# A change to a kernel

A Trainium2 kernel in raw Bass. Each change is traced through the code before it is run; then its result is given, and at the end why.

## The inputs

From the reference program:

~~~python
kernel_name = 'mk_adj_resnorm_d4_adj_64_3a7f29'
~~~

The reference program's inputs, by name, type and shape:

~~~text
x: float32 [3327, 64]
adj: float32 [3327, 3327]
L0_gnn_W: float32 [2, 128, 64]
L1_gnn_t: float32 [1]
L2_gnn_weight: float32 [64, 64]
L2_gnn_bias: float32 [64]
L3_gnn_W: float32 [64, 64]
L3_gnn_Theta: float32 [64, 64]
L3_gnn_Wq: float32 [64, 64]
L3_gnn_bq: float32 [64]
L3_gnn_Wv: float32 [64, 64]
L3_gnn_bv: float32 [64]
~~~

## The kernel

This version passes the check below. Parts that the changes do not touch are left out, as marked.

~~~python
from contextlib import ExitStack
import concourse.bass as bass
import numpy as np
from concourse import mybir
F32 = mybir.dt.float32
BF16 = mybir.dt.bfloat16
I16 = mybir.dt.int16
I8 = mybir.dt.int8
ALU = mybir.AluOpType
ACT = mybir.ActivationFunctionType
X = mybir.AxisListType.X
RMAX = bass.bass_isa.ReduceOp.max
RADD = bass.bass_isa.ReduceOp.add
N = 3327
D = 64
P = 128
NB = (N + P - 1) // P
NP = NB * P
HALF = NP // 2
HB = NB // 2
RING = 4
BANK = 512
HALF_CHUNKS = [(o, min(BANK, HALF - o)) for o in range(0, HALF, BANK)]
QUART = HALF // 2
QUART_CHUNKS = [(o, min(BANK, QUART - o)) for o in range(0, QUART, BANK)]
PIECE = 9 * P
PIECES = [(o, min(PIECE, NP - o)) for o in range(0, NP, PIECE)]
ROW_CHUNKS = [(o, min(BANK, NP - o)) for o in range(0, NP, BANK)]
LO, HI = slice(0, D), slice(D, P)
LN_EPS = 1e-5
HUGE = 1e30
NEIGHBOURS = 100
DECAY_SHIFT = 27
MARK = 1 << 14
THETA0, THETA_MAX, LAM = 0.000244, 0.0003, 0.1
WEIGHTS = ["w0_agg", "w0_self", "w1_agg", "w1_self", "decay_w", "hyper_w", "theta", "value_w", "query_w", "query_w2"]
PASSES = [("hop0", NB), ("hop1", NB), ("ode", NB), ("decay0", NB), ("decay1", NB)]
for _it in range(2):
    PASSES += [(f"{s}{_it}", NB) for s in ("edge", "att", "cos", "down", "up")]
BASE = {}
_n = 0
# ... lines 42 to 44 left out
AGGS = ["hop0", "hop1", "ode", "decay", "edge0", "down0", "up0", "edge1", "down1", "up1"]
PRODUCTS = ["att0", "cos0", "att1", "cos1"]
def thresholds(it):
    base = THETA0 + (1.0 - np.exp(-LAM * it)) * (THETA_MAX - THETA0)
    return float(base), float(min(base, 0.8)), float(min(base, 0.7))
def build_program(nc, adj, adj_t, x_nodes, x_feat, weights, rows, bq, consts, decay_consts, x_kept, out):
    ctx = ExitStack()
    with ctx:
        def sb(name, cols, dt):
            return ctx.enter_context(nc.sbuf_tensor(name, [P, cols], dt))
        def sem(name):
            return ctx.enter_context(nc.semaphore(name))
# ... lines 57 to 60 left out
        pairs = sb("pairs", 2 * NP, F32)
# ... lines 62 to 71 left out
        def work(words):
            a = arena[:, off[0]:off[0] + words]
            off[0] += words
            return a
# ... lines 76 to 97 left out
        W = {n: wt[:, i * D:(i + 1) * D] for i, n in enumerate(WEIGHTS)}
# ... lines 99 to 121 left out
        ps = ctx.enter_context(nc.psum_tensor("ps", [P, 8 * BANK], F32))
        def bank(b, cols=BANK, at=0):
            return ps[:, b * BANK + at:b * BANK + at + cols]
        def by_half(t):
            return t.rearrange("p (h b d) -> p h b d", h=2, d=D)
        def node_psum(first):
            v = ps[:, first * BANK:(first + 4) * BANK].rearrange("p (h n) -> p h n", h=2)
            return v[:, :, 0:HB * D].rearrange("p h (b d) -> p h b d", d=D)
        def halves_psum():
            return ps[:, :].rearrange("p (h n) -> p h n", h=2)[:, :, 0:HALF]
        def two(t):
            return t.rearrange("p (h n) -> p h n", h=2)
        def per_node(t):
            return t.unsqueeze(2).to_broadcast([P, NB, D])
        def per_node4(t):
            return t.rearrange("p (h b) -> p h b", h=2).unsqueeze(3).to_broadcast([P, 2, HB, D])
        def per_feature4(t):
            return t.unsqueeze(1).unsqueeze(1).to_broadcast([P, 2, HB, D])
        def stacked(t):
            return t.rearrange("p (b c d) -> p b c d", c=2, d=D)
        def blocks3(t):
            return t.rearrange("p (b d) -> p b d", d=D)
# ... lines 144 to 193 left out
        negcut_ready = sem("negcut_ready")
        pruned = sem("pruned")
        product_free = sem("product_free")
        colsum_psum = sem("colsum_psum")
# ... lines 198 to 217 left out
        def each_block(eng, body):
            head = NB % RING
            for k in range(head):
                body(k, 0)
            with eng.Fori(0, NB // RING) as i:
                for k in range(head, head + RING):
                    body(k, i)
        def landed(eng, name, k, i):
            n = BASE[name] + k
            eng.wait_ge(slot_loaded[n % RING], (n // RING + i + 1) * 16)
            return slots[n % RING]
        def slot_of(name, k):
            return slots[(BASE[name] + k) % RING]
        @block.sync
        def _(sp):
# ... lines 233 to 238 left out
            sp.dma_start(rest[:, 0:2 * P], decay_consts).then_inc(const_loaded, 16)
            def stream(name, source, quarter=None):
                def load(k, i):
                    n = BASE[name] + k
                    row = i * (RING * P) + k * P if quarter is None else i * (-RING * P) + (NB - 1 - k) * P
                    row = row if isinstance(row, int) else sp.snap(row)
                    sp.wait_ge(block_done, i * RING + (n + 1))
                    slot = slots[n % RING]
                    if quarter is None:
                        src, dst = source[bass.ds(row, P), :], slot[:, :]
                    else:
                        src = source[bass.ds(row, P), :].rearrange("p (h n) -> p h n", h=2)
                        src = src[:, :, quarter * QUART:(quarter + 1) * QUART]
                        dst = slot[:, 0:2 * QUART].rearrange("p (h n) -> p h n", h=2)
# ... lines 253 to 259 left out
            for it in range(2):
# ... lines 261 to 267 left out
                stream(f"att{it}", adj)
                stream(f"cos{it}", adj)
                stream(f"down{it}", adj)
                if it == 1:
# ... lines 272 to 278 left out
        def _(pool):
# ... lines 280 to 284 left out
            def feed(name, source):
                def copy(k, i):
                    pool.wait_ge(block_done, i * RING + (BASE[name] + k + RING - 1))
                    pool.tensor_copy(stat[:, k % 2 * D:(k % 2 + 1) * D],
                                     source[:, bass.ds(i * (RING * D) + k * D, D)]).then_inc(stat_ready, 1)
                each_block(pool, copy)
            def feed_decay(q):
                def copy(k, i):
                    pool.wait_ge(decay_used, i * RING + (q * NB + k + 3))
                    pool.tensor_copy(stat3[k % 2], support3[:, bass.ds(i * (-RING * 3 * D) + (NB - 1 - k) * 3 * D, 3 * D)])\
                        .then_inc(stat_ready, 1)
                each_block(pool, copy)
            def node_softmax(r):
                pool.wait_ge(part_max, r + 1)
                pool.partition_all_reduce(tiny["gmax"][:, :], tiny["pmax"][:, :], P, RMAX).then_inc(all_max, 1)
                pool.wait_ge(part_sum, r + 1)
                pool.partition_all_reduce(tiny["gsum"][:, :], tiny["psum_"][:, :], P, RADD).then_inc(all_sum, 1)
# ... lines 302 to 320 left out
        def _(pe):
# ... lines 322 to 331 left out
            def mm(o, l, r, start=True, stop=True):
                return pe.matmul(o, l, r, start=start, stop=stop, skip_group_check=True)
            def aggregate(name, pruned_base=None):
                def step(k, i):
                    if pruned_base is None:
                        slot = landed(pe, name, k, i)
                    else:
                        slot = slot_of(name, k)
                        pe.wait_ge(pruned, i * RING + (pruned_base + k + 1))
                    pe.wait_ge(stat_ready, i * RING + (stats_before[name] + k + 1))
                    s = stat[:, k % 2 * D:(k % 2 + 1) * D]
# ... lines 343 to 347 left out
                each_block(pe, step)
            def fold(e, right, first=4, also=None):
                pe.wait_ge(evac_act, e + 1)
                pe.wait_ge(evac_dve, e + 1)
                return to_nodes(agg_f, right, first, also)
            def to_nodes(left, right, first, also=None):
                for b in range(HB):
                    for h in range(2):
                        o = bank(first + 2 * h, at=b * D, cols=D)
                        last = mm(o, left[h * D:(h + 1) * D, b * P:(b + 1) * P], right[h * D:(h + 1) * D, :])
                        if also is not None:
                            last = mm(o, xt[h * D:(h + 1) * D, b * P:(b + 1) * P], also[h * D:(h + 1) * D, :],
                                      start=False)
                return last
            def to_features(source, first):
                for b in range(HB):
                    for h in range(2):
                        last = mm(ps[h * D:(h + 1) * D, first * BANK + b * P:first * BANK + (b + 1) * P],
                                  source[:, (h * HB + b) * D:(h * HB + b + 1) * D], ident)
                return last
            def on_both_partition_halves(left, right, h, first):
                for o, w in HALF_CHUNKS:
                    last = mm(bank(first, w, o), left[h * D:(h + 1) * D, :], right[h * D:(h + 1) * D, o:o + w])
                return last
            def to_stack(source, first):
                dst = ps[:, first * BANK:(first + 4) * BANK].bitcast(BF16)
                for b in range(NB):
                    last = pe.transpose(dst[:, b * P:(b + 1) * P], source[:, b * P:(b + 1) * P], ident_b[:, :])
                return last
            def features_round(r):
                pe.wait_ge(x_ready, r)
                to_features(cur[:, :], 0).then_inc(xt_psum, 1)
# ... lines 380 to 393 left out
            for q in range(2):
# ... lines 395 to 397 left out
                for b in range(4):
                    mm(bank(b), start_bits, ones_b[:, :])
                for b in (4 + 2 * q, 5 + 2 * q):
                    mm(bank(b), zeros_b[:, :], ones_b[:, :])
                def marks(k):
                    return nbr[(2 * q + k) % 4]
                def own_bits(k, i, c, q=q, marks=marks):
                    if c == 0:
                        pe.wait_ge(block_done, i * RING + (BASE[f"decay{q}"] + k + 1 + RING))
                    o, w = QUART_CHUNKS[c]
                    for s in range(2):
                        mm(bank(2 * s + c, w), tri, marks(k)[:, s * QUART + o:s * QUART + o + w], start=False)\
                            .then_inc(tri_done, 1)
                def step(k, i, last_block=False, q=q, marks=marks, own_bits=own_bits):
                    dw = decay[k % 2].bitcast(BF16)
                    for c, (o, w) in enumerate(QUART_CHUNKS):
                        pe.wait_ge(relu_act, i * (2 * RING) + (2 * (q * NB + k) + c + 1))
                        pe.wait_ge(relu_dve, i * (2 * RING) + (2 * (q * NB + k) + c + 1))
                        if not last_block:
                            for s in range(2):
                                mm(bank(2 * s + c, w), rest_tri, marks(k)[:, s * QUART + o:s * QUART + o + w],
                                   start=False)
                            own_bits(k + 1, i, c)
                        if c == 0:
                            pe.wait_ge(stat_ready, i * RING + (stats_before["decay"] + q * NB + k + 1))
                        for part in range(3):
                            for s in range(2):
                                last = mm(ps[s * D:(s + 1) * D, (4 + 2 * q + c) * BANK:(4 + 2 * q + c) * BANK + w],
                                          stat3[k % 2][:, part * D:(part + 1) * D],
                                          dw[:, s * QUART + o:s * QUART + o + w], start=False)
                    last.then_inc(decay_used, 1)
                for c in range(2):
                    own_bits(0, 0, c)
                with pe.Fori(0, NB // RING) as i:
                    for k in range(RING):
                        step(k, i)
                step(NB - 2, 0)
                step(NB - 1, 0, last_block=True)
            fold(3, twice[:, 0:D], first=0).then_inc(folded, 1)
            def product(name, left12, left13):
                g = PRODUCTS.index(name)
                sums = name.startswith("att")
                for b in (6, 7):
                    mm(bank(b), zeros_b[:, :], ones_b[:, :])
                def piece(k, i, c):
                    at = i * (RING * P) + k * P
                    o, w = PIECES[c]
                    buf = (k + c) % 2
                    pe.wait_ge(piece_read, i * (RING * 3) + ((g * NB + k) * 3 + c + 1))
                    for n, (left, right) in enumerate(((left12, right12), (left12, right21), (left13, right31))):
                        for s in range(0, w, BANK):
                            v = min(BANK, w - s)
                            last = mm(bank(3 * buf, v, s), left[:, bass.ds(at, P)], right[:, o + s:o + s + v],
                                      start=n == 0)
                    last.then_inc(piece_ready, 1)
                def columns(k, i):
                    if sums:
                        pe.wait_ge(rz_ready, i * RING + (g // 2 * NB + k + 1))
                        moving, s = prod[k % 2], rz32[:, k % 2 * 32:(k % 2 + 1) * 32]
                    else:
                        pe.wait_ge(pruned, i * RING + (g // 2 * 2 * NB + k + 1))
                        moving, s = slot_of(name, k), ones32[:, :]
                    for c, (o, w) in enumerate(ROW_CHUNKS):
                        r = c % 4
                        w = min(w, N - o)
                        last = mm(ps[32 * r:32 * r + 32, (6 + c // 4) * BANK:(6 + c // 4) * BANK + w], s,
                                  moving[:, o:o + w], start=False)
                    last.then_inc(product_free if sums else block_done, 1)
                    return last
                for k in range(2):
                    for c in range(3):
                        piece(k, 0, c)
                if sums:
                    with pe.Fori(0, NB // RING) as i:
                        for k in range(2, 2 + RING):
                            piece(k, i, 0)
                            columns(k - 2, i)
                            piece(k, i, 1)
                            piece(k, i, 2)
                else:
                    def block(k, i, last_block=False):
                        piece(k, i, 1)
                        piece(k, i, 2)
                        if not last_block:
                            piece(k + 1, i, 0)
                        columns(k - 2, i)
                    piece(2, 0, 0)
                    with pe.Fori(0, NB // RING - 1) as i:
                        for k in range(2, 2 + RING):
                            block(k, i)
                    for k in range(NB - RING, NB):
                        block(k, 0, last_block=k == NB - 1)
                columns(NB - 2, 0)
                columns(NB - 1, 0)
                mm(bank(0, 1), zeros_b[:, :], ones_b[:, 0:1]).then_inc(colsum_psum, 1)
                pe.wait_ge(colsum_sbuf, g + 1)
                for t in range(8):
                    last = pe.transpose(ps[:, t * P:(t + 1) * P], col_rows[:, t * P:(t + 1) * P], ident)
                last.then_inc(colsum_t, 1)
            for it in range(2):
                features_round(4 + it)
                pe.wait_ge(xt_act, 3 + it)
                pe.wait_ge(xt_dve, 3 + it)
                query = wt[:, WEIGHTS.index("query_w") * D:(WEIGHTS.index("query_w") + 2) * D]
                to_nodes(xt, W["value_w"], 0).then_inc(value_psum, 1)
                on_both_partition_halves(query, xt, 0, 4).then_inc(query_half, 1)
                pe.wait_ge(value_ready, it + 1)
                on_both_partition_halves(query, xt, 1, 0).then_inc(query_half, 1)
                pe.wait_ge(query_f32, 2 * it + 1)
                to_nodes(xt, W["hyper_w"], 4).then_inc(proj_psum, 1)
                pe.wait_ge(query_f32, 2 * it + 2)
                aggregate(f"edge{it}")
                pe.wait_ge(evac_act, 5 + 3 * it)
                pe.wait_ge(evac_dve, 5 + 3 * it)
                pe.wait_ge(proj_read, it + 1)
                for h in range(2):
                    last = on_both_partition_halves(twice, agg_f, h, 4 * h)
                last.then_inc(dup_psum, 1)
                pe.wait_ge(cut_ready, 2 * it + 2)
                product(f"att{it}", query12, query13)
                pe.wait_ge(hat_parts, 3 * it + 2)
                to_stack(hat12, 0).then_inc(hat_psum, 1)
                pe.wait_ge(hat_stacked, 2 * it + 1)
                to_stack(hat21, 4).then_inc(hat_psum, 1)
                pe.wait_ge(hat_parts, 3 * it + 3)
                pe.wait_ge(hat_dve, 2 * it + 1)
                to_stack(hat31, 0).then_inc(hat_psum, 1)
                pe.wait_ge(hat_stacked, 2 * it + 2)
                pe.wait_ge(hat_act, 2 * it + 1)
                to_stack(hat13, 4).then_inc(hat_psum, 1)
                pe.wait_ge(hat_dve, 2 * it + 2)
                pe.wait_ge(hat_act, 2 * it + 2)
                product(f"cos{it}", right12, cos13)
                aggregate(f"down{it}", pruned_base=(2 * it + 1) * NB)
                fold(5 + 3 * it, twice[:, 0:D]).then_inc(folded, 1)
                name = f"up{it}"
                pe.wait_ge(up_ready, it + 1)
                def turn(k, i, c, it=it):
                    o, w = HALF_CHUNKS[c]
                    if c == 0:
                        pe.wait_ge(col_ready, i * RING + (it * NB + k + 1))
                    pe.wait_ge(up_pruned, i * (4 * RING) + (4 * (it * NB + k) + c + 1))
                    for h in range(2):
                        for t in range(0, w, P):
                            last = mm(bank(4 + 2 * (c % 2) + h, P, t),
                                      sign_cols[k % 2][:, h * HALF + o + t:h * HALF + o + t + P], ident_b[:, :])
                    last.then_inc(signs_t, 1)
                def gather(k, i, c, it=it, name=name):
                    o, w = HALF_CHUNKS[c]
                    slot = slot_of(name, k)
                    pe.wait_ge(up_pruned, i * (4 * RING) + (4 * (it * NB + k) + c + 3))
                    if c == 0:
                        pe.wait_ge(stat_ready, i * RING + (stats_before[name] + k + 1))
                    for h in range(2):
                        last = mm(ps[h * D:(h + 1) * D, o:o + w], stat[:, k % 2 * D:(k % 2 + 1) * D],
                                  slot[:, h * HALF + o:h * HALF + o + w], start=k == 0)
                    if c == 3:
                        last.then_inc(block_done, 1)
                def up_step(k, i):
                    turn(k, i, 0)
                    if k > 0:
                        gather(k - 1, i, 3)
                    for c in range(1, 4):
                        turn(k, i, c)
                        gather(k, i, c - 1)
                each_block(pe, up_step)
                gather(NB % RING - 1 + RING, NB // RING - 1, 3)
                fold(6 + 3 * it, W["theta"]).then_inc(folded, 1)
        @block.scalar
        def _(act):
            def evac(n_done, e):
                act.wait_ge(block_done, RING + n_done)
                act.activation(agg_f[:, 0:2 * BANK], ps[:, 0:2 * BANK], ACT.Copy).then_inc(evac_act, 1)
            def features(r):
                act.wait_ge(xt_psum, r + 1)
                act.activation(xt[:, 0:2 * BANK], ps[:, 0:2 * BANK], ACT.Copy).then_inc(xt_act, 1)
            def root(dst, src, ready, n, done, bias=0.0):
                act.wait_ge(ready, n)
                act.activation(dst, src, ACT.Sqrt, bias=bias).then_inc(done, 1)
            lns = [0]
            def layernorm_root():
                lns[0] += 1
                root(small["var"][:, :], small["mean"][:, :], ln_var, lns[0], ln_sd, bias=eps_t[:, 0:1])
# ... lines 581 to 593 left out
                def relu(k, i, q=q):
                    act.wait_ge(decay_used, i * RING + (q * NB + k + 3))
                    for c, (o, w) in enumerate(QUART_CHUNKS):
                        act.wait_ge(tri_done, i * (4 * RING) + (4 * (q * NB + k) + 2 * c + 1))
                        dst = decay[k % 2].bitcast(I16)[:, o:o + w]
                        act.activation(dst, bank(c, w), ACT.Relu).then_inc(relu_act, 1)
# ... lines 600 to 603 left out
            def first_parts(n, stacks):
                act.wait_ge(cut_act, n)
                for dst, side in stacks:
                    last = act.activation(dst[side, :], part1[side, :], ACT.Copy)
                last.then_inc(stack_act, 1)
            for it in range(2):
                features(2 + it)
                act.wait_ge(parts, it + 1)
                for h in range(2):
                    act.wait_ge(query_half, 2 * it + h + 1)
                    act.activation(full[:, h * HALF:(h + 1) * HALF], bank(4 - 4 * h, HALF), ACT.Identity,
                                   bias=tiny["query_shift"][:, :], scale=D ** -0.5).then_inc(query_f32, 1)
                act.wait_ge(query_f32, 2 * it + 2)
                act.activation(part1, full, ACT.Copy).then_inc(cut_act, 1)
# ... lines 618 to 625 left out
                def exps(k, i, g):
                    act.wait_ge(negmax_ready, i * RING + (g * NB + k + 1))
                    act.activation(prod[k % 2][:, 0:N], prod[k % 2][:, 0:N], ACT.Exp, bias=negmax[:, k % 2:k % 2 + 1],
                                   accum_out=rowsum[:, k % 2:k % 2 + 1]).then_inc(exp_done, 1)
                each_block(act, lambda k, i: exps(k, i, 2 * it))
                def node_exp(r):
                    act.wait_ge(soft_bias, r + 1)
                    act.activation(small["node_e"][:, :], small["node_z"][:, :], ACT.Exp, bias=tiny["ngmax"][:, :],
                                   accum_out=tiny["psum_"][:, :]).then_inc(part_sum, 1)
                node_exp(2 * it)
                def place(dst, src):
                    return act.activation(dst, src, ACT.Copy)
# ... lines 638 to 648 left out
                def exp_and_sign(k, i):
                    g = 2 * it + 1
                    exps(k, i, g)
                    act.wait_ge(negcut_ready, i * RING + (it * NB + k + 1))
                    at = i * (RING * NP) + k * NP
                    act.activation(signs[:, bass.ds(at, N)], prod[k % 2][:, 0:N], ACT.Sign,
                                   bias=negcut[:, k % 2:k % 2 + 1]).then_inc(product_free, 1)
                act.wait_ge(hat_psum, 4 * it + 4)
# ... lines 657 to 661 left out
                def columns(k, i):
                    act.wait_ge(signs_t, i * (4 * RING) + (4 * (it * NB + k) + 4))
                    at = i * (RING * P) + k * P
                    dst = sign_cols[k % 2].rearrange("p (b n) -> p b n", b=NB)
                    act.activation(dst, signs3[:, :, bass.ds(at, P)], ACT.Copy).then_inc(col_ready, 1)
                each_block(act, columns)
                evac(BASE[f"up{it}"] + NB, 6 + 3 * it)
# ... lines 669 to 671 left out
        def _(dve):
            links = [0]
            def link(ins):
                links[0] += 1
                ins.then_inc(dve_chain, 1)
                dve.wait_ge(dve_chain, links[0])
            def evac(n_done, cols=HALF - 2 * BANK):
                dve.wait_ge(block_done, RING + n_done)
                dve.tensor_copy(agg_f[:, 2 * BANK:HALF], ps[:, 2 * BANK:HALF]).then_inc(evac_dve, 1)
            def features(r):
                dve.wait_ge(xt_psum, r + 1)
                dve.tensor_copy(xt[:, 2 * BANK:HALF], ps[:, 2 * BANK:HALF]).then_inc(xt_dve, 1)
            lns = [0]
            def layernorm():
                s, q = blocks3(scr_a), blocks3(scr_b)
                mean = small["mean"]
                link(dve.tensor_reduce(mean[:, :], s, axis=X, op=ALU.add))
                link(dve.tensor_scalar(mean[:, :], mean[:, :], 1.0 / D, None, ALU.mult))
                link(dve.tensor_tensor(s, s, per_node(mean[:, :]), ALU.subtract))
                link(dve.tensor_tensor(q, s, s, ALU.mult))
                link(dve.tensor_reduce(mean[:, :], q, axis=X, op=ALU.add))
                dve.tensor_scalar(mean[:, :], mean[:, :], 1.0 / D, None, ALU.mult).then_inc(ln_var, 1)
                lns[0] += 1
                dve.wait_ge(ln_sd, lns[0])
                link(dve.reciprocal(small["var"][:, :], small["var"][:, :]))
                return dve.tensor_tensor(blocks3(cur[:, :]), s, per_node(small["var"][:, :]), ALU.mult)
            dve.wait_ge(const_loaded, 7 * 16)
            dve.tensor_copy(ident_b[:, :], ident).then_inc(consts_cast, 1)
            dve.tensor_copy(tri, rest[:, 0:P]).then_inc(consts_cast, 1)
            dve.tensor_copy(rest_tri, rest[:, P:2 * P]).then_inc(consts_cast, 1)
            evac(BASE["hop1"])
            features(0)
            evac(BASE["ode"])
            dve.wait_ge(tanh_done, 1)
            link(dve.tensor_tensor(scr_a, scr_a, xw[:, :], ALU.add))
            layernorm().then_inc(x_ready, 1)
            evac(BASE["decay0"])
            dve.wait_ge(folded, 3)
            dve.wait_ge(x_ready, 2)
            link(dve.tensor_tensor(by_half(scr_b), node_psum(4), by_half(cur[:, :]), ALU.mult))
            link(dve.tensor_reduce(small["mean"][:, :], blocks3(scr_b), axis=X, op=ALU.add))
            link(dve.tensor_scalar(small["mean"][:, :], small["mean"][:, :], 0.01, None, ALU.mult))
            link(dve.tensor_scalar(scr_a, cur[:, :], -0.1, 1.0, ALU.mult, ALU.add))
            link(dve.tensor_tensor(blocks3(scr_a), blocks3(scr_a), per_node(small["mean"][:, :]), ALU.subtract))
            link(dve.tensor_tensor(scr_a, scr_a, cur[:, :], ALU.add))
            layernorm().then_inc(x_ready, 1)
            features(1)
            dve.wait_ge(support_psum, 1)
            sup = support3.rearrange("p (b c d) -> p b c d", c=3, d=D)
            link(dve.tensor_scalar(by_half(scr_a), node_psum(4), float(1 << DECAY_SHIFT), None, ALU.mult))
            link(dve.tensor_copy(sup[:, :, 0], blocks3(scr_a)))
            link(dve.tensor_tensor(blocks3(scr_a), blocks3(scr_a), sup[:, :, 0], ALU.subtract))
            link(dve.tensor_copy(sup[:, :, 1], blocks3(scr_a)))
            dve.tensor_tensor(sup[:, :, 2], blocks3(scr_a), sup[:, :, 1], ALU.subtract).then_inc(support_ready, 1)
            for q in range(2):
                def mask_of(k, i, q=q):
                    slot = landed(dve, f"decay{q}", k, i)
                    dve.wait_ge(decay_used, i * RING + (q * NB + k + 1))
                    dve.tensor_scalar(nbr[(2 * q + k) % 4], slot[:, 0:2 * QUART], 0.0, None, ALU.not_equal)\
                        .then_inc(block_done, 1)
                def relu(k, i, q=q):
                    for c, (o, w) in enumerate(QUART_CHUNKS):
                        dve.wait_ge(tri_done, i * (4 * RING) + (4 * (q * NB + k) + 2 * c + 2))
                        dst = decay[k % 2].bitcast(I16)[:, QUART + o:QUART + o + w]
                        dve.tensor_scalar(dst, bank(2 + c, w), 0.0, None, ALU.max).then_inc(relu_dve, 1)
                mask_of(0, 0)
                mask_of(1, 0)
                with dve.Fori(0, NB // RING) as i:
                    for k in range(RING):
                        dve.wait_ge(decay_used, i * RING + (q * NB + k + 3))
                        relu(k, i)
                        mask_of(k + 2, i)
                for k in (NB - 2, NB - 1):
                    dve.wait_ge(decay_used, q * NB + k + 3)
                    relu(k, 0)
            dve.wait_ge(decay_used, 4 + 2 * NB)
            dve.tensor_copy(agg_f[:, QUART:HALF], bank(6, QUART)).then_inc(evac_dve, 1)
            dve.wait_ge(folded, 4)
            link(dve.tensor_tensor(by_half(scr_a), node_psum(0), by_half(cur[:, :]), ALU.add))
            link(dve.tensor_tensor(by_half(scr_a), by_half(scr_a), per_feature4(decay_bias), ALU.add))
            link(layernorm())
            dve.tensor_scalar(cur[:, (NB - 1) * D:NB * D], cur[:, (NB - 1) * D:NB * D], real[:, NB - 1:NB], None,
                              ALU.mult).then_inc(x_ready, 1)
            def cut_parts(source, as_halves, stacks, n):
                dve.wait_ge(cut_act, n)
                shape = two if as_halves else (lambda t: t)
                link(dve.tensor_tensor(shape(rest), source, shape(part1), ALU.subtract))
                link(dve.tensor_copy(part2, rest))
                link(dve.tensor_tensor(part3, rest, part2, ALU.subtract))
                dve.wait_ge(stack_act, n)
                for dst, side, src in stacks:
                    last = dve.tensor_copy(dst[side, :], src[side, :])
                last.then_inc(cut_ready, 1)
            def product_piece(name, k, i, c):
                g = PRODUCTS.index(name)
                if c == 0:
                    landed(dve, name, k, i)
                    dve.wait_ge(product_free, i * RING + (g * NB + k + 1))
                o, w = PIECES[c]
                w = min(w, N - o)
                dve.wait_ge(piece_ready, i * (3 * RING) + ((g * NB + k) * 3 + c + 1))
                dve.memset(gates[:, 3 * (k % 2) + c:3 * (k % 2) + c + 1], 0.0)
                dve.tensor_tensor_reduce(out=prod[k % 2][:, o:o + w], in0=bank(3 * ((k + c) % 2), w),
                                         in1=slot_of(name, k)[:, o:o + w], scale=1.0, scalar=-3.0e38, op0=ALU.mult,
                                         op1=ALU.max, accum_out=max3[:, 3 * (k % 2) + c:3 * (k % 2) + c + 1])\
                    .then_inc(piece_read, 1)
            def product_max(name, k, i):
                g = PRODUCTS.index(name)
                dve.wait_ge(piece_read, i * (3 * RING) + ((g * NB + k) * 3 + 3 + 2))
                one = slice(k % 2, k % 2 + 1)
                red = dve.tensor_reduce(rowmax[:, one], max3[:, 3 * (k % 2):3 * (k % 2) + 3], axis=X, op=ALU.max)
                if name.startswith("att"):
                    red.then_inc(block_done, 1)
                    dve.wait_ge(block_done, i * RING + (BASE[name] + k + 1 + RING))
                else:
                    red.then_inc(rowmax_done, 1)
                    dve.wait_ge(rowmax_done, i * RING + (g // 2 * NB + k + 1))
                dve.tensor_scalar(negmax[:, one], rowmax[:, one], -1.0, None, ALU.mult).then_inc(negmax_ready, 1)
            def product_pass(name, after):
                for c in range(3):
                    product_piece(name, 0, 0, c)
                product_max(name, 0, 0)
                def block(k, i):
                    product_piece(name, k, i, 0)
                    product_piece(name, k, i, 1)
                    after(k - 1, i)
                    product_piece(name, k, i, 2)
                    product_max(name, k, i)
                block(1, 0)
                with dve.Fori(0, NB // RING) as i:
                    for k in range(2, 2 + RING):
                        block(k, i)
                after(NB - 1, 0)
            def column_sums(g, dst):
                dve.wait_ge(colsum_psum, g + 1)
                dve.tensor_copy(col_rows, ps[:, 6 * BANK:8 * BANK]).then_inc(colsum_sbuf, 1)
                dve.wait_ge(colsum_t, g + 1)
                for h, rows_, cols in ((0, (0, 4), 4), (1, (0, 2), 4), (1, (2, 3), 2)):
                    v = bank(h).rearrange("p (s r z) -> p r s z", r=4, z=32)[:, rows_[0]:rows_[1], 0:cols, 0]
                    at = 16 * h + 4 * rows_[0]
                    o = dst[:, at:at + (rows_[1] - rows_[0]) * cols].rearrange("p (r s) -> p r s", s=cols)
                    last = dve.tensor_copy(o, v)
                return last
            def node_softmax(r, threshold, dst):
                dve.tensor_reduce(tiny["pmax"][:, :], small["node_z"][:, :], axis=X, op=ALU.max).then_inc(part_max, 1)
                dve.wait_ge(all_max, r + 1)
                dve.tensor_scalar(tiny["ngmax"][:, :], tiny["gmax"][:, :], -1.0, None, ALU.mult).then_inc(soft_bias, 1)
                dve.wait_ge(all_sum, r + 1)
                link(dve.tensor_scalar(tiny["thr"][:, :], tiny["gsum"][:, :], threshold, None, ALU.mult))
                link(dve.tensor_scalar(dst, small["node_e"][:, :], tiny["thr"][:, :], None, ALU.is_ge))
            for it in range(2):
                th_comp, th_edge, th_node = thresholds(it)
                S = {n: t[:, :] for n, t in small.items()}
                features(2 + it)
                dve.tensor_scalar(tiny["query_shift"][:, :], query_bias, D ** -0.5, None, ALU.mult).then_inc(parts, 1)
                dve.wait_ge(value_psum, it + 1)
                dve.tensor_tensor(by_half(scr_a), node_psum(0), per_feature4(value_bias), ALU.add).then_inc(value_ready, 1)
                dve.wait_ge(proj_psum, it + 1)
                dve.tensor_copy(by_half(xw[:, :]), node_psum(4)).then_inc(proj_read, 1)
                dve.wait_ge(proj_read, it + 1)
                link(dve.tensor_tensor(scr_b, xw[:, :], xw[:, :], ALU.mult))
                link(dve.tensor_reduce(S["imp"], blocks3(scr_b), axis=X, op=ALU.add))
                dve.tensor_scalar(S["imp"], S["imp"], 1e-16, None, ALU.max).then_inc(struct_sq, 1)
                link(dve.tensor_tensor(scr_b, cur[:, :], cur[:, :], ALU.mult))
                link(dve.tensor_reduce(S["rnorm"], blocks3(scr_b), axis=X, op=ALU.add))
                dve.tensor_scalar(S["rnorm"], S["rnorm"], 1e-16, None, ALU.max).then_inc(norm_sq, 1)
                cut_parts(full, False, ((query12, HI, part2), (query13, HI, part3)), 2 * it + 1)
                dve.wait_ge(norm_rt, it + 1)
                link(dve.tensor_scalar(S["rnorm"], S["norm"], 1e-8, None, ALU.max))
                link(dve.reciprocal(S["rnorm"], S["rnorm"]))
                evac(BASE[f"att{it}"])
                dve.wait_ge(dup_psum, it + 1)
                cut_parts(halves_psum(), True, ((right12, HI, part2), (right21, LO, part2), (right31, LO, part3)),
                          2 * it + 2)
                def weigh(k, i):
                    dve.wait_ge(exp_done, i * RING + (2 * it * NB + k + 1))
                    dve.reciprocal(rowmax[:, k % 2:k % 2 + 1], rowsum[:, k % 2:k % 2 + 1]).then_inc(rz_done, 1)
                    dve.wait_ge(rz_done, i * RING + (it * NB + k + 1))
                    dve.tensor_scalar(rz32[:, k % 2 * 32:(k % 2 + 1) * 32], ones32[:, :], rowmax[:, k % 2:k % 2 + 1],
                                      real[:, bass.ds(i * RING + k, 1)], ALU.mult, ALU.mult).then_inc(rz_ready, 1)
                product_pass(f"att{it}", weigh)
                link(column_sums(2 * it, S["colsum"]))
                dve.wait_ge(struct_done, it + 1)
                link(dve.tensor_scalar(S["imp"], S["structural"], 0.5, None, ALU.mult))
                link(dve.scalar_tensor_tensor(out=S["imp"], in0=S["colsum"], scalar=0.5 / N, in1=S["imp"],
                                              op0=ALU.mult, op1=ALU.add))
                link(dve.tensor_tensor(S["imp"], S["imp"], real, ALU.mult))
                link(dve.tensor_tensor(S["node_z"], S["imp"], not_real, ALU.add))
                node_softmax(2 * it, th_comp, S["comp"])
                link(dve.tensor_scalar(S["blocked"], S["comp"], -HUGE, HUGE, ALU.mult, ALU.add))
                if it == 0:
                    dve.wait_ge(kept_read, 1)
                link(dve.tensor_tensor(S["rnorm"], S["rnorm"], S["comp"], ALU.mult))
                link(dve.tensor_tensor(blocks3(scr_a), blocks3(cur[:, :]), per_node(S["rnorm"]), ALU.mult))
                for n, (dst, part) in enumerate(((hat12, 0), (hat12, 1), (hat31, 0))):
                    here = stacked(dst)[:, :, part]
                    if n < 2:
                        dve.tensor_copy(here, blocks3(scr_a)).then_inc(hat_parts, 1)
                        dve.wait_ge(hat_parts, 3 * it + n + 1)
                        if n == 0:
                            link(dve.tensor_tensor(blocks3(scr_a), blocks3(scr_a), here, ALU.subtract))
                    else:
                        dve.tensor_tensor(here, blocks3(scr_a), stacked(hat12)[:, :, 1], ALU.subtract)\
                            .then_inc(hat_parts, 1)
                for n, dst in ((1, right12), (3, right31)):
                    dve.wait_ge(hat_psum, 4 * it + n)
                    dve.tensor_copy(dst[:, :], ps[:, 0:4 * BANK].bitcast(BF16)[:, 0:NP]).then_inc(hat_dve, 1)
                def prune(k, i):
                    dve.wait_ge(exp_done, i * RING + ((2 * it + 1) * NB + k + 1))
                    one = slice(k % 2, k % 2 + 1)
                    at = bass.ds(i * RING + k, 1)
                    dve.scalar_tensor_tensor(out=cut[:, one], in0=rowsum[:, one], scalar=th_edge,
                                             in1=S["blocked"][:, at], op0=ALU.mult, op1=ALU.add).then_inc(cut_done, 1)
                    dve.wait_ge(cut_done, i * RING + (it * NB + k + 1))
                    dve.tensor_scalar(negcut[:, one], cut[:, one], -1.0, None, ALU.mult).then_inc(negcut_ready, 1)
                    slot = slot_of(f"cos{it}", k)
                    dve.scalar_tensor_tensor(out=slot[:, 0:N], in0=prod[k % 2][:, 0:N], scalar=cut[:, one],
                                             in1=slot[:, 0:N], op0=ALU.is_ge, op1=ALU.mult,
                                             accum_out=S["conn"][:, at]).then_inc(pruned, 1)
                product_pass(f"cos{it}", prune)
                link(dve.memset(signs3[:, :, N:NP], 0))
                link(column_sums(2 * it + 1, S["edeg"]))
                link(dve.tensor_scalar(S["edeg"], S["edeg"], 1e-6, None, ALU.max))
                link(dve.reciprocal(S["edeg"], S["edeg"]))
                link(dve.tensor_tensor(S["imp"], S["conn"], S["norm"], ALU.mult))
                link(dve.tensor_tensor(S["imp"], S["imp"], real, ALU.mult))
                link(dve.tensor_tensor(S["node_z"], S["imp"], not_real, ALU.add))
                node_softmax(2 * it + 1, th_node, S["imp"])
                link(dve.scalar_tensor_tensor(out=S["imp"], in0=S["conn"], scalar=0.0, in1=S["imp"],
                                              op0=ALU.is_gt, op1=ALU.mult))
                link(dve.tensor_tensor(S["imp"], S["imp"], S["comp"], ALU.mult))
                dve.tensor_scalar(S["node_z"], S["conn"], 1e-6, None, ALU.max).then_inc(deg_sq, 1)
                dve.wait_ge(deg_rt, it + 1)
                link(dve.reciprocal(S["dv"], S["dv"]))
                link(dve.tensor_tensor(S["imp"], S["imp"], S["dv"], ALU.mult))
                dve.tensor_tensor(blocks3(cur[:, :]), blocks3(xw[:, :]), per_node(S["imp"]), ALU.mult)\
                    .then_inc(down_ready, 1)
                def down(k, i):
                    slot = landed(dve, f"down{it}", k, i)
                    at = i * (RING * NP) + k * NP
                    dve.scalar_tensor_tensor(out=slot[:, 0:N], in0=signs[:, bass.ds(at, N)], scalar=0.0,
                                             in1=slot[:, 0:N], op0=ALU.is_ge, op1=ALU.mult).then_inc(pruned, 1)
                each_block(dve, down)
                evac(BASE[f"up{it}"])
                dve.wait_ge(folded, 5 + 2 * it)
                dve.tensor_tensor(by_half(cur[:, :]), node_psum(4), per_node4(S["edeg"]), ALU.mult).then_inc(up_ready, 1)
                def up(k, i):
                    slot = landed(dve, f"up{it}", k, i)
                    v = slot[:, :].rearrange("p (h n) -> p h n", h=2)
                    for c, (o, w) in enumerate(HALF_CHUNKS):
                        dve.wait_ge(signs_t, i * (4 * RING) + (4 * (it * NB + k) + c + 9))
                        b = 4 + 2 * (c % 2)
                        s = ps[:, b * BANK:(b + 2) * BANK].rearrange("p (h n) -> p h n", h=2)[:, :, 0:w]
                        dve.scalar_tensor_tensor(out=v[:, :, o:o + w], in0=s, scalar=0.0, in1=v[:, :, o:o + w],
                                                 op0=ALU.is_ge, op1=ALU.mult).then_inc(up_pruned, 1)
                each_block(dve, up)
                evac(BASE[f"up{it}"] + NB)
                dve.wait_ge(folded, 6 + 2 * it)
                link(dve.tensor_tensor(by_half(scr_a), node_psum(4), per_node4(S["dv"]), ALU.mult))
                if it == 0:
                    dve.tensor_scalar(cur[:, :], scr_a, 0.0, None, ALU.max).then_inc(x_ready, 1)
                else:
                    dve.wait_ge(kept, 32)
                    link(dve.scalar_tensor_tensor(out=scr_a, in0=scr_a, scalar=0.0, in1=xw[:, :],
                                                  op0=ALU.max, op1=ALU.add))
                    layernorm().then_inc(out_ready, 1)
def kernel(x, adj, L0_gnn_W, L1_gnn_t, L2_gnn_weight, L2_gnn_bias, L3_gnn_W, L3_gnn_Theta, L3_gnn_Wq, L3_gnn_bq,
           L3_gnn_Wv, L3_gnn_bv):
    import concourse.bacc as bacc
    from concourse.bass_utils import run_bass_kernel_spmd
    def f(a):
        return np.asarray(a)
    def nodes(a):
        return np.ascontiguousarray(a.reshape(NB, P, -1).transpose(1, 0, 2).reshape(P, -1))
    x, adj = f(x), f(adj)
    xp = np.zeros((NP, D), np.float32)
    xp[:N] = x
    ap = np.zeros((NP, NP), np.float32)
    ap[:N, :N] = adj
    x_feat = np.ascontiguousarray(xp.T.reshape(D, 2, HALF).transpose(1, 0, 2).reshape(P, HALF))
    w0 = f(L0_gnn_W)
    mats = [w0[0, :D], w0[0, D:], w0[1, :D], w0[1, D:], f(L2_gnn_weight), f(L3_gnn_W), f(L3_gnn_Theta), f(L3_gnn_Wv),
            f(L3_gnn_Wq), f(L3_gnn_Wq)]
    weights = np.concatenate([np.concatenate([m, m], 0) for m in mats], 1)
    rows = np.concatenate([np.broadcast_to(f(b)[None], (P, D)) for b in (L2_gnn_bias, L3_gnn_bv)], 1)
    bq = np.concatenate([f(L3_gnn_bq)] * 2)[:, None]
    eye = np.eye(P, dtype=np.float32)
    twice = np.tile(np.eye(D, dtype=np.float32), (2, 2))
    real = np.ones((P, NB), np.float32)
    real[N - (NB - 1) * P:, NB - 1] = 0
    consts = np.concatenate([eye, twice, real, np.where(real > 0, 0, -HUGE).astype(np.float32)], 1)
    later = np.tri(P, P, -1, dtype=np.float32)
    tri = -P * later + MARK * eye
    decay_consts = np.concatenate([tri, -P - tri], 1)
    arrays = {"adj": ap, "adj_t": np.ascontiguousarray(ap.T), "x_nodes": nodes(xp), "x_feat": x_feat,
              "weights": weights, "rows": rows, "bq": bq, "consts": consts, "decay_consts": decay_consts}
    arrays = {n: np.ascontiguousarray(a) for n, a in arrays.items()}
    nc = bacc.Bacc("TRN2", target_bir_lowering=False, num_devices=1)
    args = [nc.dram_tensor(n, a.shape, F32, kind="ExternalInput").ap() for n, a in arrays.items()]
    kept = nc.dram_tensor("x_kept", (P, NB * D), F32, kind="Internal").ap()
    out = nc.dram_tensor("out", (P, NB, D), F32, kind="ExternalOutput").ap()
# ... lines 973 to 977 left out
~~~

## The check

Each version is built for the chip and then run in the instruction-level simulator with its race detector on. The run must end, and the outputs must be finite and agree with the reference within bounds. A version can fail by a data race, a semaphore race, a deadlock, NaN or inf, wrong values, a read of memory that it has not written, or a refusal by the build. The simulator fills memory that was never written with NaN and refuses most reads of bytes that still belong to an earlier tile. The race detector takes semaphore waits and drains, with what follows from them, as order. Queue order serves between TensorE's matmuls and transposes, except in the row-tile case below; on another engine it does not order a compute instruction's write after an earlier compute instruction's read, whatever the distance. It also counts as data races, when nothing orders them, two engines on one PSUM bank and 32-partition quadrant, reads included; two matmuls from different row tiles of one tiling mode into one bank and quadrant; and two Pool instructions in which different Q7 cores both read or both write the same 16 partitions, the cores being counted from each operand's start partition. A wait on an engine's compute instruction covers its earlier compute instructions. Most reads of SBUF or PSUM bytes last written under another tensor's name are refused, padding included.

## Change 1, to the kernel above

~~~diff
--- before.py
+++ after.py
@@ -476,12 +476,13 @@
                             piece(k, i, 2)
                 else:
                     def block(k, i, last_block=False):
-                        piece(k, i, 1)
                         piece(k, i, 2)
                         if not last_block:
                             piece(k + 1, i, 0)
+                            piece(k + 1, i, 1)
                         columns(k - 2, i)
                     piece(2, 0, 0)
+                    piece(2, 0, 1)
                     with pe.Fori(0, NB // RING - 1) as i:
                         for k in range(2, 2 + RING):
                             block(k, i)
@@ -767,6 +768,8 @@
                 if c == 0:
                     landed(dve, name, k, i)
                     dve.wait_ge(product_free, i * RING + (g * NB + k + 1))
+                    if name.startswith("cos") and k >= 2:
+                        dve.wait_ge(pruned, i * RING + ((g - 1) * NB + k - 1))
                 o, w = PIECES[c]
                 w = min(w, N - o)
                 dve.wait_ge(piece_ready, i * (3 * RING) + ((g * NB + k) * 3 + c + 1))
@@ -787,21 +790,28 @@
                     red.then_inc(rowmax_done, 1)
                     dve.wait_ge(rowmax_done, i * RING + (g // 2 * NB + k + 1))
                 dve.tensor_scalar(negmax[:, one], rowmax[:, one], -1.0, None, ALU.mult).then_inc(negmax_ready, 1)
-            def product_pass(name, after):
+            def product_pass(name, scale, finish=None):
                 for c in range(3):
                     product_piece(name, 0, 0, c)
                 product_max(name, 0, 0)
                 def block(k, i):
                     product_piece(name, k, i, 0)
+                    if finish is not None:
+                        scale(k - 1, i)
                     product_piece(name, k, i, 1)
-                    after(k - 1, i)
+                    if finish is None:
+                        scale(k - 1, i)
                     product_piece(name, k, i, 2)
                     product_max(name, k, i)
+                    if finish is not None:
+                        finish(k - 1, i)
                 block(1, 0)
                 with dve.Fori(0, NB // RING) as i:
                     for k in range(2, 2 + RING):
                         block(k, i)
-                after(NB - 1, 0)
+                scale(NB - 1, 0)
+                if finish is not None:
+                    finish(NB - 1, 0)
             def column_sums(g, dst):
                 dve.wait_ge(colsum_psum, g + 1)
                 dve.tensor_copy(col_rows, ps[:, 6 * BANK:8 * BANK]).then_inc(colsum_sbuf, 1)
@@ -876,7 +886,7 @@
                 for n, dst in ((1, right12), (3, right31)):
                     dve.wait_ge(hat_psum, 4 * it + n)
                     dve.tensor_copy(dst[:, :], ps[:, 0:4 * BANK].bitcast(BF16)[:, 0:NP]).then_inc(hat_dve, 1)
-                def prune(k, i):
+                def cut_of(k, i):
                     dve.wait_ge(exp_done, i * RING + ((2 * it + 1) * NB + k + 1))
                     one = slice(k % 2, k % 2 + 1)
                     at = bass.ds(i * RING + k, 1)
@@ -884,11 +894,14 @@
                                              in1=S["blocked"][:, at], op0=ALU.mult, op1=ALU.add).then_inc(cut_done, 1)
                     dve.wait_ge(cut_done, i * RING + (it * NB + k + 1))
                     dve.tensor_scalar(negcut[:, one], cut[:, one], -1.0, None, ALU.mult).then_inc(negcut_ready, 1)
+                def prune(k, i):
+                    one = slice(k % 2, k % 2 + 1)
+                    at = bass.ds(i * RING + k, 1)
                     slot = slot_of(f"cos{it}", k)
                     dve.scalar_tensor_tensor(out=slot[:, 0:N], in0=prod[k % 2][:, 0:N], scalar=cut[:, one],
                                              in1=slot[:, 0:N], op0=ALU.is_ge, op1=ALU.mult,
                                              accum_out=S["conn"][:, at]).then_inc(pruned, 1)
-                product_pass(f"cos{it}", prune)
+                product_pass(f"cos{it}", cut_of, prune)
                 link(dve.memset(signs3[:, :, N:NP], 0))
                 link(column_sums(2 * it + 1, S["edeg"]))
                 link(dve.tensor_scalar(S["edeg"], S["edeg"], 1e-6, None, ALU.max))
~~~

### Trace

1. The hunks, in order.
- PE `product`, non-`sums` branch: piece (k,1) moves one block earlier, so `block` issues (k,2), (k+1,0), (k+1,1), `columns(k-2)`. `piece(2, 0, 1)` joins the prologue. This touches banks 0-5, `piece_ready` and `piece_read`.
- DVE `product_piece`: a new wait on `pruned` for cos with k >= 2.
- DVE `product_pass`: `after` becomes `scale` plus an optional `finish`. For cos, `scale(k-1)` follows piece 0 and `finish(k-1)` follows `product_max(k)`.
- `prune` is split. `cut_of` writes `cut` and `negcut`; `prune` reads `prod`, `cut` and the slot, and writes the slot and `conn`.
- The cos call passes both functions; the att call is untouched.

2. Is each PE piece still issued once and in order? The prologue gives (0,0..2), (1,0..2), (2,0), (2,1). Block 2 gives (2,2), (3,0), (3,1), and block 5 gives (5,2), (6,0), (6,1). Fori has 26//4 - 1 = 5 trips, so its last block is 21, giving (21,2), (22,0), (22,1). The static blocks 22 to 25 run with i=0, and block 25 gives only (25,2). That makes 78 pieces in increasing index, so DVE's `piece_ready` count (g*NB+k)*3+c+1 still names its own piece.

3. Can a piece overwrite a bank that DVE still reads? Piece index m = 3k+c uses buffer (k+c)%2, which is m%2, and waits `piece_read` >= base+m+1. The initial value is in left-out lines. `product_max` waits for +3+2 after three pieces, which fits a head start of 2, so the PE wait means that m-2 has been read. Piece (3,1), m=10, waits for m=8, which is (2,2), in the same buffer. The wait travels with the piece. Columns use banks 6 and 7 only, so no bank is newly shared.

4. Can the PE order block DVE? Piece (k,1) now waits for DVE to read (k-1,2), and only then does PE reach `columns(k-3)`, which waits for prune(k-3).
- Middle trip, k=10: PE block 9 issues (9,2), (10,0), (10,1), columns(7). DVE needs (9,2), already issued, to read it. Prune(7) was issued at the end of DVE block 8, before any piece of block 9. No cycle appears.
- Last trips: columns(23) in PE block 25 needs prune(23), from DVE block 24. Columns(24) needs prune(24), from DVE block 25, whose piece (25,2) precedes columns(23) on PE. Columns(25) needs the final `finish`, which waits on nothing from PE.

5. Does the slot ring stall? DVE piece (k,0) needs the load of block k, which needs `columns(k-4)` through `block_done`. That column call ends PE block k-2, before (k,0) in PE block k-1, and needs prune(k-4), issued at the end of DVE block k-3. For k=4, columns(0) needs prune(0), issued at the end of DVE block 1. Hence the load of slot 4 can start.

6. ACT against DVE. ACT runs exps(k), then Sign(k), which waits for `negcut_ready`, then exps(k+1).
- DVE block 1 reads piece (1,0), then cut_of(0) waits for exp(0). That needs negmax(0), issued by `product_max(name, 0, 0)`. Negcut(0) then frees Sign(0).
- DVE block 2 waits `product_free` for Sign(0), then cut_of(1) waits for exp(1), which needs negmax(1) from block 1. The chain advances.
- After block 25, scale(25) waits for exp(25), whose negmax(25) is already issued, and finish(25) follows.

7. Prune(k-2) reads `prod[k%2]`, and piece (k,0) writes that buffer right after block k-1. Is the write ordered after the read? Prune(k-2) is now the last instruction of block k-1, so neither piece (k-1,2) nor `product_max(k-1)` fences it any longer. The check says that queue order on an engine other than TensorE does not order a compute instruction's write after an earlier compute instruction's read, so a wait or an explicit drain is needed. The added one is `dve.wait_ge(pruned, i * RING + ((g - 1) * NB + k - 1))`.
- cos0, k=2, i=0: value 1, exactly prune(0).
- k=5, i=5: 20+4=24, prune(23), for block 25.
- cos1, g=3: base 2*NB=52, matching one cos and one down pass of 26 each.

Each value is reached by an instruction already issued, so there is no self-deadlock, and only DVE increments `pruned`. For k=0 and 1 no earlier prune of this pass exists. After cos0's last prune the linked memset waits long before att1 writes `prod`.

8. Does ACT overwrite `prod` while the late prune reads it? Exps(k) writes `prod[k%2]` only after `negmax_ready` of k. DVE issues that after block k's `pruned` wait, so prune(k-2) is finished. Sign(k-1) and prune(k-1) both only read `prod`.

9. `cut` now lives longer, from cut_of(k-1) in block k to prune(k-1) at its end. The next writer of that column is cut_of(k+1) in block k+2. Piece (k+2,0) has just waited for prune(k), and a wait covers earlier DVE instructions, so prune(k-1) and the negcut read are covered. For the tail, cut_of(25) rewrites column 1, last read by prune(23), and block 25 waited for 24. The read after write is closed by `dve.wait_ge(cut_done, ...)` inside cut_of.

10. `negcut`: cut_of(k-1) overwrites the bias of Sign(k-3), and piece (k,0) has waited for Sign(k-2) through `product_free`. ACT is FIFO and the wait covers earlier instructions. Moving cut_of after piece 0 and not before it keeps this.

11. The small columns. Exps(k) rewrites `rowsum[k%2]` after negmax(k), and cut_of(k-2) read it under a `cut_done` wait earlier. Negmax(k) replaces the bias read by exps(k-2); cut_of(k-1) in the same block waited for exp(k-1). Rowmax(k) against the negmax(k-2) read is closed by those same DVE waits. Column `max3` was read by reduce(k-2), completed under `rowmax_done`.

12. The slot: prune(k-1) writes bytes that pieces (k-1,c) read. `product_max(k-1)` waited for all three `piece_read` counts, which closes the write after read. PE's columns wait for `pruned`, and the next load waits for `block_done` from columns. `conn` column i*4+k-1 is still written once per block; `one` and `at` are redefined in `prune`.

13. Att path: `finish` is None, so `scale` is called after piece 1 as `after` was, and in the tail as well. Operands and shapes are the former ones, so legality and space do not move.

14. Weighing. The riskiest new access is the write of `prod[k%2]` by piece (k,0) straight after prune(k-2) on DVE, and the added `pruned` wait closes it with exact values at the first and last trips. The same wait covers `cut`, and `product_free` covers `negcut`. No cycle was found among PE, DVE, ACT and the loads. The trace depends on unseen lines for the head starts, which the change leaves alone. The forecast is that the version passes.

Verdict before the run: it passes the check (chance of passing: 93 in 100).

### Result

The version passed the check.

## Why change 1 passed

A near version failed with a data race:

~~~text
RaceCondition: Single-core race (core 0)
WRITE(pairs) without proper synchronization with prior op READ(pairs) which is DVE instruction #612, but this WRITE is only synchronized with DVE instructions through #610.
[cut]
~~~

From that version to this one:

~~~diff
--- before.py
+++ after.py
@@ -769,4 +769,6 @@
                     landed(dve, name, k, i)
                     dve.wait_ge(product_free, i * RING + (g * NB + k + 1))
+                    if name.startswith("cos") and k >= 2:
+                        dve.wait_ge(pruned, i * RING + ((g - 1) * NB + k - 1))
                 o, w = PIECES[c]
                 w = min(w, N - o)
~~~

The easiest break is the reuse of `prod[k % 2]` in the cos pass. `finish(k - 1, i)` now comes last in the block, so the `prune` that reads `prod[k % 2]` has only `landed`, `product_free` and `piece_ready` between it and the next write there, piece (k,0). None of them covers that `prune`. The check says that queue order outside TensorE does not order a write after an earlier read; that rule decides the case. `dve.wait_ge(pruned, i * RING + ((g - 1) * NB + k - 1))` supplies the order: 1 at cos0 k=2, which is `prune` of block 0, and 24 at block 25, which is `prune` of block 23. In the kernel before the change, `prune` stood before piece (k,2), and the `piece_read` wait in `product_max` covered it.

The near version differs only by lacking this wait. Its WRITE(pairs) is ordered through DVE #610 while the reader is #612. Likely #612 is `prune`, #610 the `tensor_reduce` covered by the `rowmax_done` wait, and the writer the `tensor_tensor_reduce` of a piece 0. The message does not name them, and the lines that place `prod` in `pairs` are left out.

On a chip. No chip run of this version is shown, and a pass in the simulator leaves that open.

The trace in hindsight. Step 7 decided it: it found that `prune` of block k-2 had lost its `piece_read` fence and recounted the `pruned` values 1, 24 and base 52, all of which hold. Steps 3, 5 and 6 rest on head starts in left-out lines: two for `piece_read`, four for `block_done`, two for `product_free`. The pass settles, in the simulator, the doubts over a PE, DVE and ACT cycle (steps 4 to 6) and over `cut`, `negcut` and `rowsum` (steps 9 to 11). The near version's race confirms that the added wait is needed and not redundant.

To carry over. When the last reader of a double buffer moves behind the wait that used to cover it on the same VectorE queue, look for a new wait on that reader before the next write, and recount its value at the first and last trips and in the second pass.
